# A change to a kernel

A Trainium2 kernel in Tile for eight cores. Each change is traced through the code before it is run; then its result is given, and at the end why.

## The inputs

From the reference program:

~~~python
kernel_name = 'mk_prb_d2_jaxref_r8_ee9512'
~~~

The reference program's inputs, by name, type and shape, before any split over the cores:

~~~text
L0_attn_x: bfloat16 [8, 512, 128]
L0_attn_kernel: bfloat16 [3, 16, 128, 64]
L0_attn_WO: bfloat16 [1, 1024, 128]
L0_ffn_W_r: bfloat16 [128, 128]
L0_ffn_W_k: bfloat16 [128, 128]
L0_ffn_W_v: bfloat16 [128, 128]
L0_ffn_mu_r: bfloat16 [128]
L0_ffn_mu_k: bfloat16 [128]
L1_attn_Wq: bfloat16 [256, 128]
L1_attn_Wk: bfloat16 [256, 128]
L1_attn_Wv: bfloat16 [128, 128]
L1_attn_Wo: bfloat16 [128, 128]
L1_attn_gamma: bfloat16 [16]
L1_attn_beta: bfloat16 [16]
L1_ffn_router_w: bfloat16 [8, 128]
L1_ffn_w1: bfloat16 [8, 128, 512]
L1_ffn_b1: bfloat16 [8, 512]
L1_ffn_w2: bfloat16 [8, 512, 128]
L1_ffn_b2: bfloat16 [8, 128]
~~~

## The kernel

This version passes the check below.

~~~python
import concourse.bass as bass
import concourse.tile as tile
from concourse import mybir
from concourse.masks import make_identity
F32 = mybir.dt.float32
BF = mybir.dt.bfloat16
I32 = mybir.dt.int32
ALU = mybir.AluOpType
ACT = mybir.ActivationFunctionType
AX = mybir.AxisListType
ET = mybir.EngineType
S = 512
C = 128
H0 = 16
D0 = 64
E = 8
HID = 512
CAP = 129
ROUNDS = 7
GUARD = 40.0
FORCE_SAFE = False
def input_shard_spec():
    return {"L0_attn_x": (("core_a", "core_b", "hbm"), None, None)}
class Plan:
    def __init__(self, slots, start, given):
        self.ops, self.slots, self.start, self.given = [], dict(slots), dict(start), dict(given)
    def op(self, eng, dur, fn, needs=(), gives=(), alloc=None, frees=None):
        self.ops.append(dict(eng=eng, dur=dur, fn=fn, needs=tuple(needs), gives=tuple(gives), alloc=alloc, frees=frees, i=len(self.ops)))
    def run(self):
        ops = self.ops
        maker = {t: o for o in ops for t in o["gives"]}
        users = {}
        for o in ops:
            for t in o["needs"]:
                assert t in maker or t in self.given, t
                users.setdefault(t, []).append(o)
        prio = {}
        def rank(o):
            if o["i"] not in prio:
                prio[o["i"]] = o["dur"] + max([rank(u) + 0.2 for t in o["gives"] for u in users.get(t, [])], default=0.0)
            return prio[o["i"]]
        for o in ops:
            rank(o)
        done = {t: (v, None) for t, v in self.given.items()}
        free = dict(self.start)
        avail = {c: [0.0] * n for c, n in self.slots.items()}
        held = {}
        users_ = {}
        for o in ops:
            users_[o["frees"]] = users_.get(o["frees"], 0) + 1
        left = list(ops)
        order = []
        while left:
            best = None
            for o in left:
                if any(t not in done for t in o["needs"]):
                    continue
                t0 = free[o["eng"]]
                for t in o["needs"]:
                    w, e = done[t]
                    t0 = max(t0, w + (0.13 if e == o["eng"] else 0.2))
                if o["alloc"]:
                    a = avail[o["alloc"][0]]
                    if not a:
                        continue
                    t0 = max(t0, min(a))
                key = (round(t0, 1), -prio[o["i"]], o["i"])
                if best is None or key < best[0]:
                    best = (key, t0, o)
            assert best is not None, [o["gives"] for o in left]
            _, t0, o = best
            left.remove(o)
            end = t0 + o["dur"]
            free[o["eng"]] = end
            if o["alloc"]:
                a = avail[o["alloc"][0]]
                a.remove(min(a))
                held[o["alloc"][1]] = o["alloc"][0]
            if o["frees"]:
                users_[o["frees"]] -= 1
                if not users_[o["frees"]]:
                    avail[held.pop(o["frees"])].append(end + 0.2)
            for t in o["gives"]:
                done[t] = (end, o["eng"])
            order.append((t0, o["i"], o))
        order.sort(key=lambda x: x[:2])
        return [o for _, _, o in order]
def kernel(tc, ins, outs):
    nc = tc.nc
    out = outs[0]
    x_in = ins["L0_attn_x"]
    V, A, T, G = nc.vector, nc.scalar, nc.tensor, nc.gpsimd
    with (
        tc.sbuf_pool(name="const", bufs=1) as cp,
        tc.sbuf_pool(name="work", bufs=2) as wp,
        tc.psum_pool(name="psA", bufs=2) as psA,
        tc.psum_pool(name="psM", bufs=4) as psM,
    ):
        def mm():
            return psM.tile([128, 512], F32, name="mm", tag="mm")
        def mmb():
            return psM.tile([128, 512], BF, name="mmb", tag="mm")
        def big():
            return psA.tile([128, 2, 512], F32, name="sc", tag="sc")
        def flat(ap):
            return ap.rearrange("p a b -> p (a b)")
        def col(i, base=0):
            lo_ = base + 256 * (i // 2) + i % 2
            return slice(lo_, lo_ + 255, 2)
        def paired(ap):
            return ap.rearrange("c (h p t) -> c h t p", h=2, t=2)
        x_sb = cp.tile([128, 4, C], BF, name="x_sb")
        ker = ins["L0_attn_kernel"]
        wq = cp.tile([128, H0, D0], BF, name="wq")
        wk = cp.tile([128, H0, D0], BF, name="wk")
        wv = cp.tile([128, H0, D0], BF, name="wv")
        kv = [ker[i].rearrange("h m d -> m h d") for i in range(3)]
        HG = 4
        nc.sync.dma_start(out=x_sb[:].rearrange("p (h t) c -> p h (t c)", h=2), in_=x_in[0].rearrange("(h p t) c -> p h (t c)", h=2, t=2))
        nc.scalar.dma_start(out=wq[:, 0:HG], in_=kv[0][:, 0:HG])
        nc.sync.dma_start(out=wk[:, 0:HG], in_=kv[1][:, 0:HG])
        nc.scalar.dma_start(out=wq[:, HG:], in_=kv[0][:, HG:])
        nc.sync.dma_start(out=wk[:, HG:], in_=kv[1][:, HG:])
        nc.sync.dma_start(out=wv[:, 0:8], in_=kv[2][:, 0:8])
        nc.sync.dma_start(out=wv[:, 8:16], in_=kv[2][:, 8:16])
        wsm = cp.tile([128, 3, C], BF, name="wsm")
        for i, n in enumerate(["L0_ffn_W_r", "L0_ffn_W_k", "L0_ffn_W_v"]):
            nc.sync.dma_start(out=wsm[:, i, :], in_=ins[n][:, :])
        rows = cp.tile([1, 2 * C + 32], BF, name="rows")
        wo0 = cp.tile([128, 8, C], BF, name="wo0")
        wo_v = ins["L0_attn_WO"][0].rearrange("(d j hh) m -> hh d j m", j=8, hh=2)
        for hh in range(2):
            nc.sync.dma_start(out=wo0[64 * hh:64 * hh + 64, :, :], in_=wo_v[hh])
        w1qk = cp.tile([128, 4, C], BF, name="w1qk")
        nc.sync.dma_start(out=w1qk[:, 0:2, :], in_=ins["L1_attn_Wq"].rearrange("(i p) c -> p i c", p=128))
        nc.sync.dma_start(out=w1qk[:, 2:4, :], in_=ins["L1_attn_Wk"].rearrange("(i p) c -> p i c", p=128))
        w1vo = cp.tile([128, 2, C], BF, name="w1vo")
        nc.sync.dma_start(out=w1vo[:, 0, :], in_=ins["L1_attn_Wv"][:, :])
        nc.sync.dma_start(out=w1vo[:, 1, :], in_=ins["L1_attn_Wo"][:, :])
        rw = cp.tile([E, C], BF, name="rw")
        nc.sync.dma_start(out=rw[:], in_=ins["L1_ffn_router_w"][:, :])
        w1 = cp.tile([128, E, HID], BF, name="w1")
        hT = cp.tile([128, E, 4, S], BF, name="hT")
        w1b = hT[:].rearrange("p e k s -> p (e k s)")[:, 0:E * HID].rearrange("p (e h) -> p e h", e=E)
        w1_v = ins["L1_ffn_w1"].rearrange("e d h -> d e h")
        nc.sync.dma_start(out=w1[:], in_=w1_v)
        nc.sync.dma_start(out=w1b, in_=w1_v[127:128].to_broadcast([128, E, HID]))
        w2 = cp.tile([128, E, 4, C], BF, name="w2")
        nc.sync.dma_start(out=w2[:], in_=ins["L1_ffn_w2"].rearrange("e (k p) d -> p e k d", p=128))
        b2p = cp.tile([128, C], BF, name="b2p")
        ms = tc.manual_schedule(engines={ET.PE, ET.Activation, ET.DVE, ET.Pool})
        ms.__enter__()
        ident = cp.tile([128, 128], BF, name="ident")
        make_identity(nc, ident[:])
        nhalf = cp.tile([128, 4], F32, name="nhalf")
        G.memset(nhalf[:], -0.5)
        dum = cp.tile([1, 1], F32, name="dum")
        G.memset(dum[:], 0.0)
        onesf = cp.tile([128, 128], F32, name="onesf")
        G.memset(onesf[:], 1.0)
        xnT = cp.tile([128, S + 2], BF, name="xnT")
        G.memset(xnT[:, 0:2], 0.0)
        ones1 = cp.tile([1, 1], BF, name="ones1")
        identf = cp.tile([128, 128], F32, name="identf")
        bd = cp.tile([128, 8, 16], BF, name="bd")
        bdf = flat(bd[:])
        cent = cp.tile([128, 128], BF, name="cent")
        par = cp.tile([128, 2], F32, name="par")
        wide = cp.tile([128, 8], F32, name="wide")
        jst = cp.tile([128, ROUNDS], F32, name="jst")
        jv = cp.tile([128, 1], F32, name="jv")
        ii = cp.tile([128, 1], I32, name="ii")
        m127 = cp.tile([128, 2], F32, name="m127")
        G.memset(bd[:], 1.0)
        G.affine_select(out=bd[:], in_=bd[:], pattern=[[-16, 8], [0, 16]], compare_op=ALU.is_ge, fill=0.0, base=0, channel_multiplier=1)
        G.affine_select(out=bd[:], in_=bd[:], pattern=[[16, 8], [0, 16]], compare_op=ALU.is_ge, fill=0.0, base=15, channel_multiplier=-1)
        G.iota(ii[:], pattern=[[0, 1]], base=0, channel_multiplier=1)
        ssq = cp.tile([128, 2, 2], F32, name="ssq")
        safe = cp.tile([128, 3], F32, name="safe")
        lim = -1.0 if FORCE_SAFE else 2.0 * GUARD * 65536.0 / 128.0
        def sumsq(grp):
            hs = slice(0, HG) if grp == 0 else slice(HG, H0)
            n = (HG if grp == 0 else H0 - HG) * D0
            for i, w in enumerate([wq, wk]):
                junk = wp.tile([128, 1024], BF, name="junk", tag="junk")
                A.activation(out=junk[:, 0:n], in_=flat(w[:, hs]), func=ACT.Square, accum_out=ssq[:, grp, i:i + 1])
        def guard(grp):
            p = mm()
            for i in range(2):
                T.matmul(p[:, 0:1], lhsT=onesf[:], rhs=ssq[:, grp, i:i + 1], start=(i == 0), stop=(i == 1))
            V.tensor_scalar(out=safe[:, grp:grp + 1], in0=p[:, 0:1], scalar1=lim, scalar2=None, op0=ALU.is_lt)
        def both():
            V.tensor_tensor(out=safe[:, 2:3], in0=safe[:, 0:1], in1=safe[:, 1:2], op=ALU.mult)
        sumsq(0)
        def ln_stats(src, n, pow_now=True):
            st = wp.tile([128, 4, 6], F32, name="st")
            mv = wp.tile([128, 4, 2], F32, name="mv")
            for t in range(n):
                V.bn_stats(out=st[:, t, :], in_=src[t])
            for t in range(n):
                V.bn_aggr(out=mv[:, t, :], in_=st[:, t, :])
            ve = wp.tile([128, 4], F32, name="ve")
            V.tensor_scalar(out=ve[:, 0:n], in0=mv[:, 0:n, 1], scalar1=1e-5, scalar2=None, op0=ALU.add)
            rs = wp.tile([128, 4], F32, name="rs")
            if not pow_now:
                return mv, rs, ve
            G.tensor_tensor(out=rs[:, 0:n], in0=ve[:, 0:n], in1=nhalf[:, 0:n], op=ALU.pow)
            return mv, rs
        def ln_apply(src, n, mv, rs, xn):
            for t in range(n):
                V.tensor_scalar(out=xn[:, t, :], in0=src[t], scalar1=mv[:, t, 0:1], scalar2=rs[:, t:t + 1], op0=ALU.subtract, op1=ALU.mult)
        wqs = cp.tile([128, H0, D0], BF, name="wqs")
        def fold_q(eng, grp, hs):
            eng.tensor_scalar(out=flat(wqs[:, hs]), in0=flat(wq[:, hs]), scalar1=safe[:, grp:grp + 1], scalar2=None, op0=ALU.mult)
        def dve_consts():
            V.scalar_tensor_tensor(out=cent[:], in0=bdf, scalar=-1.0 / 16, in1=ident[:], op0=ALU.mult, op1=ALU.add)
            V.tensor_copy(out=wide[:], in_=bd[:, :, 0])
            for o in range(2):
                V.tensor_reduce(out=par[:, o:o + 1], in_=wide[:, o:8:2], axis=AX.X, op=ALU.add)
            V.tensor_scalar(out=ii[:], in0=ii[:], scalar1=15, scalar2=None, op0=ALU.bitwise_and)
            V.tensor_copy(out=jv[:], in_=ii[:])
            V.tensor_scalar(out=jv[:], in0=jv[:], scalar1=1.0, scalar2=None, op0=ALU.add)
            for r in range(ROUNDS):
                V.tensor_scalar(out=jst[:, r:r + 1], in0=jv[:], scalar1=float(16.0 ** -(r + 1)), scalar2=None, op0=ALU.mult)
        src0 = [x_sb[:, t, :] for t in range(4)]
        mv0, rs0 = ln_stats(src0, 4)
        dve_consts()
        guard(0)
        fold_q(V, 0, slice(0, HG))
        nc.gpsimd.dma_start(out=rows[:, 0:C], in_=ins["L0_ffn_mu_r"][None, :])
        nc.gpsimd.dma_start(out=rows[:, C:2 * C], in_=ins["L0_ffn_mu_k"][None, :])
        nc.gpsimd.dma_start(out=rows[:, 2 * C:2 * C + 16], in_=ins["L1_attn_gamma"][None, :])
        nc.gpsimd.dma_start(out=rows[:, 2 * C + 16:2 * C + 32], in_=ins["L1_attn_beta"][None, :])
        xn = cp.tile([128, 4, C], BF, name="xn0")
        ln_apply(src0, 4, mv0, rs0, xn)
        sumsq(1)
        tp = mmb()
        for t in range(4):
            T.transpose(tp[:, 128 * t:128 * t + 128], xn[:, t, :], ident[:])
        V.tensor_copy(out=paired(xnT[:, 2:2 + S]), in_=tp[:].rearrange("c (h t p) -> c h t p", h=2, t=2))
        xcur = xnT[:, 2:2 + S]
        SC = 1.0 / (D0 * D0 * H0)
        v_sb = cp.tile([128, 4, H0, D0 + 1], BF, name="v_sb")
        G.memset(v_sb[:, :, :, D0:D0 + 1], 1.0)
        qT = cp.tile([128, 8, S], BF, name="qT")
        kT = cp.tile([128, 8, S], BF, name="kT")
        attnT = cp.tile([128, 8, S], BF, name="attnT")
        pend = []
        later = []
        def projq(j):
            p = mm()
            T.matmul(p[:], lhsT=flat(wqs[:, 2 * j:2 * j + 2, :]), rhs=xcur, start=True, stop=True)
            pend.append(lambda: V.tensor_copy(out=qT[:, j, :], in_=p[:]))
        def projk(j):
            p = mm()
            T.matmul(p[:], lhsT=flat(wk[:, 2 * j:2 * j + 2, :]), rhs=xcur, start=True, stop=True)
            pend.append(lambda: (A.copy if j < 2 else V.tensor_copy)(out=kT[:, j, :], in_=p[:]))
        def projv(half, kt):
            p = mm()
            T.matmul(p[:], lhsT=xnT[:, 2 + 128 * kt:2 + 128 * kt + 128], rhs=flat(wv[:, 8 * half:8 * half + 8, :]), start=True, stop=True)
            pend.append(lambda: V.tensor_copy(out=v_sb[:, kt, 8 * half:8 * half + 8, 0:D0], in_=p[:].rearrange("p (a b) -> p a b", a=8)))
        def copies():
            while pend:
                pend.pop(0)()
        units = [(j, h) for j in range(4) for h in range(2)] + [(j, 0) for j in range(4, 8)] + [(j, 1) for j in range(4, 8)]
        eTs, aps, scs = {}, {}, {}
        def score(u, c):
            j, half = units[u]
            sc = big()
            for w in range(2):
                kt = 2 * c + w
                for hh in range(2):
                    lo = 64 * hh
                    T.matmul(sc[:, hh, 256 * w:256 * w + 256], lhsT=kT[lo:lo + 64, j, 128 * kt:128 * kt + 128], rhs=qT[lo:lo + 64, j, 256 * half:256 * half + 256], start=True, stop=True)
            scs[u, c] = sc
        def expo(u, c):
            if c == 0:
                eTs[u] = wp.tile([128, 2, 2, 512], BF, name="eT", tag="eT", bufs=3)
            A.activation(out=eTs[u][:, c], in_=scs.pop((u, c))[:], func=ACT.Exp, scale=SC)
        xt = {}
        def av_pe(u):
            j, half = units[u]
            eT = eTs.pop(u)
            a = mm()
            xt[u] = a
            for hh in range(2):
                for qt in range(2):
                    o = 65 * (2 * hh + qt)
                    for kt in range(4):
                        lo = 256 * (kt % 2) + 128 * qt
                        T.matmul(a[:, o:o + 65], lhsT=eT[:, kt // 2, hh, lo:lo + 128], rhs=v_sb[:, kt, 2 * j + hh, :], start=(kt == 0), stop=(kt == 3))
        def av_norm(u):
            av4 = xt[u][:, 0:260].rearrange("p (h q c) -> p h q c", h=2, q=2)
            rec = wp.tile([128, 2, 2], F32, name="rec", tag="rec")
            V.reciprocal(out=rec[:], in_=av4[:, :, :, D0])
            ap = wp.tile([128, 2, 2 * D0], BF, name="ap", tag="ap", bufs=3)
            V.tensor_tensor(out=ap[:].rearrange("p q (h d) -> p h q d", h=2), in0=av4[:, :, :, 0:D0], in1=rec[:].unsqueeze(3).to_broadcast([128, 2, 2, D0]), op=ALU.mult)
            aps[u] = ap
        tps = {}
        def tp_pe(u):
            ap = aps.pop(u)
            t_ = mmb()[:, 0:256]
            for q in range(2):
                T.transpose(t_[:, 128 * q:128 * q + 128], ap[:, q, :], ident[:])
            tps[u] = t_
        def tp_copy(u):
            j, half = units[u]
            V.tensor_copy(out=attnT[:, j, 256 * half:256 * half + 256], in_=tps.pop(u))
        xr = cp.tile([128, 4, C], F32, name="xr")
        v1 = cp.tile([128, 4, 16, 9], BF, name="v1")
        wos = cp.tile([128, 8, C], BF, name="wos")
        def fold_o():
            G.tensor_scalar(out=flat(wos[:]), in0=flat(wo0[:]), scalar1=safe[:, 2:3], scalar2=None, op0=ALU.mult)
        def pool_consts():
            G.memset(ones1[:], 1.0)
            G.tensor_copy(out=xr[:], in_=x_sb[:])
            make_identity(nc, identf[:])
            G.memset(m127[:], 1.0)
            G.affine_select(out=m127[:, 0:1], in_=m127[:, 0:1], pattern=[[0, 1]], compare_op=ALU.is_ge, fill=0.0, base=126, channel_multiplier=-1)
            G.affine_select(out=m127[:, 1:2], in_=m127[:, 1:2], pattern=[[0, 1]], compare_op=ALU.is_ge, fill=0.0, base=-127, channel_multiplier=1)
            G.memset(v1[:, :, :, 8:9], 1.0)
            G.memset(b2p[:], 0.0)
            for e in range(E):
                nc.gpsimd.dma_start(out=b2p[16 * e:16 * e + 1, :], in_=ins["L1_ffn_b2"][e:e + 1, :])
            for e in range(E):
                G.tensor_tensor(out=w1[:, e, :], in0=w1[:, e, :], in1=w1b[:, e, :], op=ALU.subtract)
            nc.gpsimd.dma_start(out=w1[127:128, :, :], in_=ins["L1_ffn_b1"][None, :, :])
        cols = cp.tile([128, 4], F32, name="cols")
        grow = cp.tile([1, 2, 8, 16], BF, name="grow")
        gb = cp.tile([128, 2, 2], F32, name="gb")
        om = cp.tile([128, 2], F32, name="om")
        mur, muk, gam, bet = (cols[:, i:i + 1] for i in range(4))
        def columns():
            for i in range(2):
                V.tensor_copy(out=grow[:, i], in_=rows[:, 2 * C + 16 * i:2 * C + 16 * i + 16].unsqueeze(1).to_broadcast([1, 8, 16]))
            p = mm()
            for i, r in enumerate([rows[:, 0:C], rows[:, C:2 * C], flat(grow[:, 0]), flat(grow[:, 1])]):
                T.matmul(p[:, i:i + 1], lhsT=r, rhs=ones1[:], start=True, stop=True)
            V.tensor_copy(out=cols[:], in_=p[:, 0:4])
            for o in range(2):
                V.tensor_scalar(out=gb[:, o, :], in0=cols[:, 2:4], scalar1=par[:, o:o + 1], scalar2=None, op0=ALU.mult)
            V.tensor_scalar(out=om[:], in0=cols[:, 0:2], scalar1=-1.0, scalar2=1.0, op0=ALU.mult, op1=ALU.add)
        wrT = cp.tile([128, 2, C], BF, name="wrT")
        wkT = cp.tile([128, 2, C], BF, name="wkT")
        wvT = cp.tile([128, C], BF, name="wvT")
        def ffn_weights():
            t_ = mmb()
            for i in range(3):
                T.transpose(t_[:, 128 * i:128 * i + 128], wsm[:, i, :], ident[:])
            for i, (mu, w) in enumerate([(mur, wrT), (muk, wkT)]):
                V.tensor_scalar(out=w[:, 0, :], in0=t_[:, 128 * i:128 * i + 128], scalar1=mu, scalar2=None, op0=ALU.mult)
                V.tensor_scalar(out=w[:, 1, :], in0=t_[:, 128 * i:128 * i + 128], scalar1=om[:, i:i + 1], scalar2=None, op0=ALU.mult)
            V.tensor_scalar(out=wvT[:], in0=t_[:, 256:384], scalar1=0.5, scalar2=None, op0=ALU.mult)
        th = cp.tile([128, 512], F32, name="th")
        kr = cp.tile([128, 512], BF, name="kr")
        ka = cp.tile([128, 512], BF, name="ka")
        resid = cp.tile([128, 512], F32, name="resid")
        def ffn_r():
            zp = mm()
            for t in range(4):
                T.matmul(zp[:, 128 * t:128 * t + 128], lhsT=xnT[:, col(t, 2)], rhs=wrT[:, 0, :], start=True, stop=False)
                T.matmul(zp[:, 128 * t:128 * t + 128], lhsT=xnT[:, col(t, 1)], rhs=wrT[:, 1, :], start=False, stop=True)
            later.append(lambda: A.activation(out=th[:], in_=zp[:], func=ACT.Tanh, scale=0.5))
        def ffn_k():
            kp = mm()
            T.matmul(kp[:], lhsT=wkT[:, 0, :], rhs=xcur, start=True, stop=False)
            T.matmul(kp[:], lhsT=wkT[:, 1, :], rhs=xnT[:, 1:1 + S], start=False, stop=True)
            V.tensor_scalar(out=kr[:], in0=kp[:], scalar1=0.0, scalar2=None, op0=ALU.max)
            G.tensor_tensor(out=ka[:], in0=kr[:], in1=kr[:], op=ALU.mult)
        def ffn_v():
            vp = mm()
            for t in range(4):
                T.matmul(vp[:, 128 * t:128 * t + 128], lhsT=ka[:, col(t)], rhs=wvT[:], start=True, stop=True)
            V.scalar_tensor_tensor(out=resid[:], in0=th[:], scalar=1.0, in1=vp[:], op0=ALU.add, op1=ALU.mult)
        w1qkT = cp.tile([128, 4 * C], BF, name="w1qkT")
        wvo = cp.tile([128, 264], BF, name="wvo")
        def l1_weights_a():
            p = mm()
            for i in range(4):
                T.matmul(p[:, 128 * i:128 * i + 128], lhsT=w1qk[:, i, :], rhs=cent[:], start=True, stop=True)
            V.tensor_copy(out=w1qkT[:], in_=p[:])
        def l1_weights_b():
            t_ = mmb()
            for i in range(2):
                T.transpose(t_[:, 128 * i:128 * i + 128], w1vo[:, i, :], ident[:])
            T.transpose(t_[:, 256:264], rw[:], ident[0:8, 0:8])
            V.tensor_copy(out=wvo[:], in_=t_[:, 0:264])
        flag = cp.tile([1, 1], I32, name="flag")
        def set_flag():
            V.tensor_scalar(out=flag[:], in0=safe[0:1, 2:3], scalar1=-1.0, scalar2=1.0, op0=ALU.mult, op1=ALU.add)
        def fallback(fv):
            wqf = wq[:].rearrange("p a b -> p (a b)")
            wkf = wk[:].rearrange("p a b -> p (a b)")
            wof = wo0[:].rearrange("p a b -> p (a b)")
            xrf = xr[:].rearrange("p a b -> p (a b)")
            with tc.If(fv == 1, preferred_fallthrough_block=False):
                xp = wp.tile([128, 2, 2, 128], BF, name="xp", bufs=1)
                V.tensor_copy(out=xp[:], in_=paired(xcur))
                p = mm()
                pb = p[:].bitcast(BF)
                with tc.For_i(0, 8 * 128, 128) as woff, tc.For_i(0, S, 128) as toff:
                    ws = wp.tile([128, 4, 128], BF, name="ws", bufs=1)
                    for i, w in enumerate([wqf, wkf, wof]):
                        V.tensor_copy(out=ws[:, i, :], in_=w[:, bass.ds(woff, 128)])
                    xs = wp.tile([128, 128], BF, name="xs", bufs=1)
                    V.tensor_copy(out=xs[:], in_=xp[:].rearrange("c h t p -> c (h t p)")[:, bass.ds(toff, 128)])
                    vs = wp.tile([128, 4, 2 * (D0 + 1)], BF, name="vs", bufs=1)
                    V.tensor_copy(out=vs[:], in_=v_sb[:].rearrange("p k h c -> p k (h c)")[:, :, bass.ds((woff // 128) * (2 * (D0 + 1)), 2 * (D0 + 1))])
                    T.matmul(p[:], lhsT=ws[:, 1, :], rhs=xcur, start=True, stop=True)
                    ks = wp.tile([128, S], BF, name="ks", bufs=1)
                    V.tensor_copy(out=ks[:], in_=p[:])
                    T.matmul(p[:, 0:128], lhsT=ws[:, 0, :], rhs=xs[:], start=True, stop=True)
                    qs = wp.tile([128, 128], BF, name="qs", bufs=1)
                    V.tensor_copy(out=qs[:], in_=p[:, 0:128])
                    aps_ = wp.tile([128, 2 * D0], BF, name="aps", bufs=1)
                    for hh in range(2):
                        lo_ = 64 * hh
                        T.matmul(p[:], lhsT=qs[lo_:lo_ + 64, :], rhs=ks[lo_:lo_ + 64, :], start=True, stop=True)
                        mx = wp.tile([128, 1], F32, name="mx", bufs=1)
                        V.tensor_reduce(out=mx[:], in_=p[:], axis=AX.X, op=ALU.max)
                        V.tensor_scalar(out=mx[:], in0=mx[:], scalar1=-SC, scalar2=None, op0=ALU.mult)
                        pe = wp.tile([128, S], BF, name="pe", bufs=1)
                        A.activation(out=pe[:], in_=p[:], func=ACT.Exp, scale=SC, bias=mx[:])
                        for kt in range(4):
                            T.transpose(pb[:, 128 * kt:128 * kt + 128], pe[:, 128 * kt:128 * kt + 128], ident[:])
                        pT = wp.tile([128, S], BF, name="pT", bufs=1)
                        V.tensor_copy(out=pT[:], in_=pb[:, 0:512])
                        for kt in range(4):
                            T.matmul(p[:, 0:65], lhsT=pT[:, 128 * kt:128 * kt + 128], rhs=vs[:, kt, 65 * hh:65 * hh + 65], start=(kt == 0), stop=(kt == 3))
                        rec = wp.tile([128, 1], F32, name="recs", bufs=1)
                        V.reciprocal(out=rec[:], in_=p[:, 64:65])
                        V.tensor_scalar(out=aps_[:, lo_:lo_ + 64], in0=p[:, 0:64], scalar1=rec[:], scalar2=None, op0=ALU.mult)
                    T.transpose(pb[:, 0:128], aps_[:], ident[:])
                    aT = wp.tile([128, 128], BF, name="aT", bufs=1)
                    V.tensor_copy(out=aT[:], in_=pb[:, 0:128])
                    T.matmul(p[:, 0:128], lhsT=aT[:], rhs=ws[:, 2, :], start=True, stop=True)
                    V.tensor_tensor(out=xrf[:, bass.ds(toff, 128)], in0=xrf[:, bass.ds(toff, 128)], in1=p[:, 0:128], op=ALU.add)
        x1 = cp.tile([128, 4, C], F32, name="x1")
        x2T = cp.tile([128, S], BF, name="x2T")
        x2o = cp.tile([128, S], BF, name="x2o")
        xn2 = cp.tile([128, 4, C], BF, name="xn2")
        pr = cp.tile([128, S], F32, name="pr")
        qn = cp.tile([128, 2, 2, S], BF, name="qn")
        kn = cp.tile([128, 2, S], BF, name="kn")
        yat = cp.tile([128, 4, 128], BF, name="yat")
        yT = cp.tile([128, S], BF, name="yT")
        lnst = {}
        def cs(h):
            return slice(256 * h, 256 * h + 256)
        def base(h):
            G.tensor_tensor(out=flat(xr[:, 2 * h:2 * h + 2]), in0=resid[:, cs(h)], in1=flat(xr[:, 2 * h:2 * h + 2]), op=ALU.add)
        wop = {}
        def wo_mm(h, js):
            if h not in wop:
                wop[h] = mm()
            op = wop[h]
            for t in range(2):
                for j in js:
                    T.matmul(op[:, 128 * t:128 * t + 128], lhsT=attnT[:, j, col(2 * h + t)], rhs=wos[:, j, :], start=(j == 0 and t == 0), stop=(j == 7 and t == 1))
        def wo_add(h):
            V.tensor_tensor(out=flat(x1[:, 2 * h:2 * h + 2]), in0=flat(xr[:, 2 * h:2 * h + 2]), in1=wop[h][:, 0:256], op=ALU.add)
            lnst[h] = ln_stats([x1[:, 2 * h + t, :] for t in range(2)], 2, pow_now=h == 0)
        def l1_norm(h):
            ln_apply([x1[:, 2 * h + t, :] for t in range(2)], 2, *lnst[h][:2], xn2[:, 2 * h:2 * h + 2])
        def ln_pow(h):
            _, rs, ve = lnst[h]
            G.tensor_tensor(out=rs[:, 0:2], in0=ve[:, 0:2], in1=nhalf[:, 0:2], op=ALU.pow)
        def x2_pe(h):
            t_ = mmb()
            for t in range(2):
                T.transpose(t_[:, 128 * t:128 * t + 128], xn2[:, 2 * h + t, :], ident[:])
            return t_
        def x2_dve(h, w, t_):
            tv = t_[:, 0:256].rearrange("c (t p) -> c t p", t=2)
            if w == "T":
                V.tensor_copy(out=x2T[:, cs(h)].rearrange("c (p t) -> c t p", t=2), in_=tv)
            else:
                V.tensor_scalar(out=x2o[:, cs(h)].rearrange("c (p t) -> c t p", t=2), in0=tv, scalar1=m127[:, 0:1], scalar2=m127[:, 1:2], op0=ALU.mult, op1=ALU.add)
        lgs = []
        def router_pe():
            lp = mm()
            for t in range(4):
                T.matmul(lp[:, 8 * t:8 * t + 8], lhsT=x2T[:, 128 * t:128 * t + 128], rhs=wvo[:, 256:264], start=True, stop=True)
            return lp
        def router_max(lp):
            lpv = lp[:, 0:32].rearrange("p (t e) -> p t e", t=4)
            mx4 = wp.tile([128, 4], F32, name="mx4")
            V.tensor_reduce(out=mx4[:], in_=lpv, axis=AX.X, op=ALU.max)
            lg = wp.tile([128, 4, E], F32, name="lg")
            V.tensor_tensor(out=lg[:], in0=lpv, in1=mx4[:].unsqueeze(2).to_broadcast([128, 4, E]), op=ALU.subtract)
            lgs.append(lg)
        def router_tanh():
            A.activation(out=lgs[0][:], in_=lgs[0][:], func=ACT.Tanh, scale=0.5)
        def l1_router2():
            lg = lgs[0]
            rd = wp.tile([128, 4, E], F32, name="rd")
            V.tensor_scalar(out=rd[:], in0=lg[:], scalar1=-1.0, scalar2=1.0, op0=ALU.mult, op1=ALU.add)
            V.reciprocal(out=rd[:], in_=rd[:])
            V.scalar_tensor_tensor(out=lg[:], in0=lg[:], scalar=1.0, in1=rd[:], op0=ALU.add, op1=ALU.mult)
            sm = wp.tile([128, 4], F32, name="sm")
            V.tensor_reduce(out=sm[:], in_=lg[:], axis=AX.X, op=ALU.add)
            V.reciprocal(out=sm[:], in_=sm[:])
            prb = wp.tile([128, 4, E, 16], F32, name="prb")
            V.tensor_tensor(out=prb[:], in0=lg[:].unsqueeze(3).to_broadcast([128, 4, E, 16]), in1=sm[:].unsqueeze(2).unsqueeze(3).to_broadcast([128, 4, E, 16]), op=ALU.mult)
            lgs.append(prb)
        def pr_pe():
            prb = lgs[1]
            pp = mm()
            for t in range(4):
                T.transpose(pp[:, 128 * t:128 * t + 128], flat(prb[:, t]), identf[:])
            return pp
        qsq = cp.tile([128, 2, 2, 512], BF, name="qsq")
        qkn = cp.tile([128, 2, 2, 512], BF, name="qkn")
        va = cp.tile([128, 2, 64], F32, name="va")
        yy = cp.tile([128, 2, 64], F32, name="yy")
        t1 = cp.tile([128, 2, 64], F32, name="t1")
        def qk_pe(h, t):
            p = mm()
            c0 = 256 * h + 128 * t
            T.matmul(p[:], lhsT=x2T[:, c0:c0 + 128], rhs=w1qkT[:], start=True, stop=True)
            return p
        def qk_sq(h, t, p):
            A.activation(out=qsq[:, h, t], in_=p[:], func=ACT.Square, scale=0.25)
        def qk_red(h, t):
            V.tensor_reduce(out=va[:, h, 32 * t:32 * t + 32], in_=qsq[:, h, t].rearrange("p (g f) -> p g f", f=16), axis=AX.X, op=ALU.add)
        def qk_seed(h):
            V.tensor_scalar(out=va[:, h], in0=va[:, h], scalar1=1e-5, scalar2=None, op0=ALU.add)
            V.tensor_scalar(out=t1[:, h].bitcast(I32), in0=va[:, h].bitcast(I32), scalar1=1, scalar2=None, op0=ALU.arith_shift_right)
        def qk_newton(h):
            y_, t_, v_ = yy[:, h], t1[:, h], va[:, h]
            G.tensor_scalar(out=y_.bitcast(I32), in0=t_.bitcast(I32), scalar1=-1.0, scalar2=float(0x5F3759DF), op0=ALU.mult, op1=ALU.add)
            for _ in range(2):
                G.tensor_tensor(out=t_, in0=y_, in1=y_, op=ALU.mult)
                G.tensor_tensor(out=t_, in0=t_, in1=v_, op=ALU.mult)
                G.tensor_scalar(out=t_, in0=t_, scalar1=-0.5, scalar2=1.5, op0=ALU.mult, op1=ALU.add)
                G.tensor_tensor(out=y_, in0=y_, in1=t_, op=ALU.mult)
        def qk_norm(h, t, p):
            V.tensor_tensor(out=qkn[:, h, t].rearrange("p (g f) -> p g f", f=16), in0=p[:].rearrange("p (g f) -> p g f", f=16), in1=yy[:, h, 32 * t:32 * t + 32].unsqueeze(2).to_broadcast([128, 32, 16]), op=ALU.mult)
        def qk_tr(h, z):
            t_ = mmb()
            tv = t_[:].rearrange("p (i t c) -> p i t c", i=2, t=2)
            for i in range(2):
                for t in range(2):
                    T.transpose(tv[:, i, t, :], qkn[:, h, t, 256 * z + 128 * i:256 * z + 128 * i + 128], ident[:])
            return t_
        def qk_aff(h, z, t_):
            tf = t_[:].rearrange("p (i c) -> p i c", i=2)
            if z == 0:
                for o in range(2):
                    V.tensor_scalar(out=qn[:, :, o, cs(h)], in0=tf, scalar1=gb[:, o, 0:1], scalar2=gb[:, o, 1:2], op0=ALU.mult, op1=ALU.add)
            else:
                V.tensor_scalar(out=kn[:, :, cs(h)], in0=tf, scalar1=gam, scalar2=bet, op0=ALU.mult, op1=ALU.add)
        def v_pe(h):
            p = mm()
            for t in range(2):
                T.matmul(p[:, 128 * t:128 * t + 128], lhsT=x2T[:, 256 * h + 128 * t:256 * h + 128 * t + 128], rhs=wvo[:, 0:128], start=True, stop=True)
            return p
        def v_dve(h, p):
            V.tensor_copy(out=v1[:, 2 * h:2 * h + 2, :, 0:8], in_=p[:, 0:256].rearrange("p (t n d) -> p t n d", t=2, n=16))
        def expert_pe(e, h):
            p = big()
            pv = p[:].rearrange("p a (b c) -> p (a b) c", b=2)
            for k in range(4):
                T.matmul(pv[:, k, :], lhsT=w1[:, e, 128 * k:128 * k + 128], rhs=x2o[:, cs(h)], start=True, stop=True)
            return pv
        def expert_act(e, h, pv):
            A.activation(out=hT[:, e, :, cs(h)], in_=pv, func=ACT.Gelu)
        sqs = {}
        def sq_pe(h, hf, gp, kind):
            t0 = 2 * h
            if kind == "d":
                n, blocks = 256, [(0, t0, t0, 1), (128, t0 + 1, t0 + 1, 1)]
            elif kind == "l":
                n, blocks = 128, [(0, t0, t0 + 1, 1)]
            else:
                n, blocks = 256, [(0, kind, t0, 2)]
            p = big()
            for o in range(2):
                for col, st, q0, nq in blocks:
                    for w in range(2):
                        r0 = 32 * (2 * gp + w)
                        T.matmul(p[:, w, o * n + col:o * n + col + 128 * nq], lhsT=kn[r0:r0 + 32, hf, 128 * st:128 * st + 128], rhs=qn[r0:r0 + 32, hf, o, 128 * q0:128 * (q0 + nq)], start=True, stop=True)
            return p
        def sq_act(h, hf, gp, kind, p):
            n = 128 if kind == "l" else 256
            s_ = wp.tile([128, 2, 2, n], BF, name="s%s" % kind, tag="s%s" % kind, bufs=3)
            A.activation(out=s_[:].rearrange("p a b c -> p a (b c)"), in_=p[:, :, 0:2 * n], func=ACT.Square, scale=0.25)
            sqs[h, hf, gp, kind] = s_
        def sq_mask(h, hf, gp):
            sv = sqs[h, hf, gp, "d"][:].rearrange("p a b (t c) -> p (a b t) c", c=128)
            G.affine_select(out=sv, in_=sv, pattern=[[0, 8], [1, 128]], compare_op=ALU.is_ge, fill=0.0, base=0, channel_multiplier=-1)
        def sqav(h, hf, gp, a):
            t0 = 2 * h
            d, l_ = sqs[h, hf, gp, "d"], sqs[h, hf, gp, "l"]
            for w in range(2):
                for o in range(2):
                    hd = 8 * hf + 2 * (2 * gp + w) + o
                    for t in range(2):
                        for st in range(t0 + t + 1):
                            if st < t0:
                                l = sqs[h, hf, gp, st][:, w, o, 128 * t:128 * t + 128]
                            elif st == t0 + t:
                                l = d[:, w, o, 128 * t:128 * t + 128]
                            else:
                                l = l_[:, w, o, :]
                            T.matmul(a[:, t, hd, :], lhsT=l, rhs=v1[:, st, hd, :], start=(st == 0), stop=(st == t0 + t))
        def avtile():
            return mm()[:, 0:288].rearrange("p (t n c) -> p t n c", t=2, n=16)
        def attn_norm(h, a):
            den = wp.tile([128, 2, 16], F32, name="den")
            V.tensor_scalar(out=den[:], in0=a[:, :, :, 8], scalar1=1e-5, scalar2=None, op0=ALU.add)
            V.reciprocal(out=den[:], in_=den[:])
            V.tensor_tensor(out=yat[:, 2 * h:2 * h + 2].rearrange("p t (n d) -> p t n d", d=8), in0=a[:, :, :, 0:8], in1=den[:].unsqueeze(3).to_broadcast([128, 2, 16, 8]), op=ALU.mult)
        def yt_pe(h):
            t_ = mmb()
            for t in range(2):
                T.transpose(t_[:, 128 * t:128 * t + 128], yat[:, 2 * h + t], ident[:])
            return t_
        def yt_dve(h, t_):
            V.tensor_copy(out=yT[:, cs(h)], in_=t_[:, 0:256])
        lo = cp.tile([128, 1], F32, name="lo")
        thr = cp.tile([128, 1], F32, name="thr")
        cmpj = cp.tile([128, S], BF, name="cmpj")
        def search_cmp(r):
            t_ = jst[:, 0:1] if r == 0 else thr[:]
            cnt = wp.tile([128, 1], F32, name="cnt")
            V.tensor_scalar(out=cmpj[:], in0=pr[:], scalar1=t_, scalar2=0.0, op0=ALU.is_ge, op1=ALU.add, accum_out=cnt[:])
            ind = wp.tile([128, 1], BF, name="ind", bufs=ROUNDS)
            V.tensor_scalar(out=ind[:], in0=cnt[:], scalar1=float(CAP) - 0.5, scalar2=float(16.0 ** -(r + 1)), op0=ALU.is_ge, op1=ALU.mult)
            return ind
        def search_pe(r, n, inds):
            for i in range(r + 1):
                T.matmul(n[:, r:r + 1], lhsT=bdf, rhs=inds[i][:], start=(i == 0), stop=(i == r))
        def search_upd(r, n):
            if r + 1 < ROUNDS:
                V.tensor_tensor(out=thr[:], in0=n[:, r:r + 1], in1=jst[:, r + 1:r + 2], op=ALU.add)
            else:
                V.tensor_copy(out=lo[:], in_=n[:, r:r + 1])
        gT = cp.tile([128, S], BF, name="gT")
        gt = cp.tile([128, 4, E], F32, name="gt")
        def gates_g():
            V.scalar_tensor_tensor(out=gT[:], in0=pr[:], scalar=lo[:], in1=pr[:], op0=ALU.is_ge, op1=ALU.mult)
        def gates_pe():
            t_ = mmb()
            for t in range(4):
                T.transpose(t_[:, 128 * t:128 * t + 128], gT[:, col(t)], ident[:])
            return t_
        def gates_dve(t_):
            V.tensor_copy(out=gt[:], in_=t_[:].rearrange("p (t e j) -> p t e j", t=4, e=8)[:, :, :, 0])
        mine = cp.tile([128, 4, C], BF, name="mine")
        def ao_pe(h):
            p = mm()
            for t in range(2):
                T.matmul(p[:, 128 * t:128 * t + 128], lhsT=yT[:, col(2 * h + t)], rhs=wvo[:, 128:256], start=True, stop=False)
                T.matmul(p[:, 128 * t:128 * t + 128], lhsT=gT[:, col(2 * h + t)], rhs=b2p[:], start=False, stop=True)
            return p
        def ao_dve(h, p):
            x1h = flat(x1[:, 2 * h:2 * h + 2])
            V.tensor_tensor(out=x1h, in0=p[:, 0:256], in1=x1h, op=ALU.add)
        def y_pe(h, e):
            p = mm()
            for t in range(2):
                for k in range(4):
                    T.matmul(p[:, 128 * t:128 * t + 128], lhsT=hT[:, e, k, col(2 * h + t)], rhs=w2[:, e, k, :], start=(k == 0), stop=(k == 3))
            return p
        def y_dve(h, e, p):
            for t in range(2):
                dst = mine if e == E - 1 else x1
                V.scalar_tensor_tensor(out=dst[:, 2 * h + t, :], in0=p[:, 128 * t:128 * t + 128], scalar=gt[:, 2 * h + t, e:e + 1], in1=x1[:, 2 * h + t, :], op0=ALU.mult, op1=ALU.add)
        def gather(h, eng):
            every = cp.tile([128, 8, 2 * C], BF, name="every%d" % h)
            with tc.collective(replica_groups=[list(range(8))], shared_outs=[every[:]], sems=1) as cc:
                (recv,) = cc.sems
                cc.remote_dma_broadcast_einops(every[:], flat(mine[:, 2 * h:2 * h + 2]), remote_sem=recv, repeat="R p f -> S p R f")
                cc.wait_inc(recv, 16, acquire=[every[:]])
            ov = out.rearrange("r (h p t) c -> h p r (t c)", h=2, t=2)[h]
            for r in range(0, 8, 2):
                eng(r).dma_start(out=ov[:, r:r + 2], in_=every[:, r:r + 2])
        for j in range(2):
            projq(j)
            projk(j)
        copies()
        score(0, 0)
        score(0, 1)
        for kt in range(2):
            projv(0, kt)
        copies()
        def guard1():
            guard(1)
            both()
            set_flag()
            fold_q(V, 1, slice(HG, 8))
            fold_q(G, 1, slice(8, H0))
            pool_consts()
        def q(j):
            return lambda: projq(j)
        def k(j):
            return lambda: projk(j)
        def v(kt):
            return lambda: projv(1, kt)
        fills = {
            0: [lambda: projv(0, 2), lambda: projv(0, 3)],
            1: [q(2)],
            2: [k(2), v(0)],
            3: [q(3), columns],
            4: [k(3), v(1)],
            5: [q(4), v(2)],
            6: [k(4), q(5)],
            7: [k(5), v(3)],
            8: [q(6), k(6)],
            9: [q(7), k(7)],
            10: [ffn_weights, fold_o],
            11: [ffn_r, ffn_k],
            12: [ffn_v, lambda: base(0), lambda: base(1), lambda: wo_mm(0, range(0, 3))],
            13: [l1_weights_a, lambda: wo_mm(0, range(3, 7))],
            14: [l1_weights_b],
        }
        for u in range(16):
            if u == 11:
                fv = nc.values_load(flag[0:1, 0:1], min_val=0, max_val=1)
                fallback(fv)
            expo(u, 0)
            if u > 0:
                score(u, 1)
            expo(u, 1)
            while later:
                later.pop()()
            if u == 14:
                wo_mm(0, range(7, 8))
                wo_add(0)
            if u == 1:
                score(2, 0)
            if u == 15:
                break
            if u > 0:
                av_pe(u - 1)
            if u != 1 and u + 1 < 16:
                score(u + 1, 0)
            if u >= 12:
                tp_pe(u - 2)
                tp_copy(u - 2)
            for f in fills.get(u, []):
                f()
            if 2 <= u < 12:
                tp_pe(u - 2)
            if u >= 1:
                av_norm(u - 1)
            copies()
            if u == 0:
                guard1()
            if 2 <= u < 12:
                tp_copy(u - 2)
        A.activation(out=dum[:], in_=dum[:], func=ACT.Gelu)
        P = Plan(
            slots={"mm": 4, "big": 2},
            start={"PE": 0.3, "ACT": 2.8, "DVE": 0.1, "POOL": 0.9},
            given={"exp14": 0.0, "exp15": 1.44, "ap13": 0.0, "rs0": 0.9},
        )
        st = {}
        def pe(dur, fn, **k):
            P.op("PE", dur, fn, **k)
        def act(dur, fn, **k):
            P.op("ACT", dur, fn, **k)
        def dve(dur, fn, **k):
            P.op("DVE", dur, fn, **k)
        def pool(dur, fn, **k):
            P.op("POOL", dur, fn, **k)
        def put(key, fn):
            def f():
                st[key] = fn()
            return f
        dve(0.52, lambda: l1_norm(0), needs=["rs0"], gives=["xn2_0"])
        for h in range(2):
            pe(0.13, put(("x2", h), lambda h=h: x2_pe(h)), needs=["xn2_%d" % h], gives=["x2p%d" % h], alloc=("mm", "x2%d" % h))
            dve(0.33, lambda h=h: x2_dve(h, "T", st["x2", h]), needs=["x2p%d" % h], gives=["x2T%d" % h], frees="x2%d" % h)
            dve(0.45, lambda h=h: x2_dve(h, "o", st["x2", h]), needs=["x2p%d" % h], gives=["x2o%d" % h], frees="x2%d" % h)
        for u in (14, 15):
            pe(0.53, lambda u=u: av_pe(u), needs=["exp%d" % u], gives=["avp%d" % u], alloc=("mm", "av%d" % u))
            dve(0.56, lambda u=u: av_norm(u), needs=["avp%d" % u], gives=["ap%d" % u], frees="av%d" % u)
        for u in (13, 14, 15):
            pe(0.13, lambda u=u: tp_pe(u), needs=["ap%d" % u], gives=["tpp%d" % u], alloc=("mm", "tp%d" % u))
            dve(0.2, lambda u=u: tp_copy(u), needs=["tpp%d" % u], gives=["at%d" % u], frees="tp%d" % u)
        pe(0.95, lambda: wo_mm(1, range(7)), needs=["at13", "at14"], gives=["woa"], alloc=("mm", "wo"))
        pe(0.15, lambda: wo_mm(1, range(7, 8)), needs=["woa", "at15"], gives=["wob"])
        dve(1.27, lambda: wo_add(1), needs=["wob"], gives=["st1"], frees="wo")
        pool(0.66, lambda: ln_pow(1), needs=["st1"], gives=["rs1"])
        dve(0.52, lambda: l1_norm(1), needs=["rs1"], gives=["xn2_1"])
        pe(0.1, put("lp", lambda: router_pe()), needs=["x2T0", "x2T1"], gives=["lpp"], alloc=("mm", "lp"))
        dve(0.35, lambda: router_max(st["lp"]), needs=["lpp"], gives=["lg"], frees="lp")
        act(0.12, lambda: router_tanh(), needs=["lg"], gives=["tnh"])
        dve(1.89, lambda: l1_router2(), needs=["tnh"], gives=["prb"])
        pe(0.6, put("pp", lambda: pr_pe()), needs=["prb"], gives=["ppp"], alloc=("mm", "pp"))
        dve(0.6, lambda: V.tensor_copy(out=pr[:], in_=st["pp"][:]), needs=["ppp"], gives=["thr0"], frees="pp")
        for r in range(ROUNDS):
            dve(0.86, put(("ind", r), lambda r=r: search_cmp(r)), needs=["thr%d" % r], gives=["ind%d" % r])
            def sp(r=r):
                if r == 0:
                    st["n"] = mm()
                search_pe(r, st["n"], [st["ind", i] for i in range(r + 1)])
            pe(0.05, sp, needs=["ind%d" % r], gives=["n%d" % r], alloc=("mm", "n") if r == 0 else None)
            dve(0.1, lambda r=r: search_upd(r, st["n"]), needs=["n%d" % r], gives=["thr%d" % (r + 1)], frees="n" if r == ROUNDS - 1 else None)
        dve(0.66, lambda: gates_g(), needs=["thr%d" % ROUNDS], gives=["gT"])
        pe(0.3, put("gp", lambda: gates_pe()), needs=["gT"], gives=["gtp"], alloc=("mm", "gp"))
        dve(0.1, lambda: gates_dve(st["gp"]), needs=["gtp"], gives=["gt"], frees="gp")
        for h in range(2):
            for t in range(2):
                pe(0.27, put(("qk", h, t), lambda h=h, t=t: qk_pe(h, t)), needs=["x2T%d" % h], gives=["qkp%d%d" % (h, t)], alloc=("mm", "qk%d%d" % (h, t)))
                act(0.48, lambda h=h, t=t: qk_sq(h, t, st["qk", h, t]), needs=["qkp%d%d" % (h, t)], gives=["sq%d%d" % (h, t)])
                dve(0.6, lambda h=h, t=t: qk_red(h, t), needs=["sq%d%d" % (h, t)], gives=["va%d%d" % (h, t)])
            dve(0.33, lambda h=h: qk_seed(h), needs=["va%d0" % h, "va%d1" % h], gives=["seed%d" % h])
            pool(3.1, lambda h=h: qk_newton(h), needs=["seed%d" % h], gives=["yy%d" % h])
            for t in range(2):
                dve(0.6, lambda h=h, t=t: qk_norm(h, t, st["qk", h, t]), needs=["yy%d" % h], gives=["qkn%d%d" % (h, t)], frees="qk%d%d" % (h, t))
            for z in range(2):
                pe(0.3, put(("qo", h, z), lambda h=h, z=z: qk_tr(h, z)), needs=["qkn%d0" % h, "qkn%d1" % h], gives=["qop%d%d" % (h, z)], alloc=("mm", "qo%d%d" % (h, z)))
                dve(0.92 if z == 0 else 0.46, lambda h=h, z=z: qk_aff(h, z, st["qo", h, z]), needs=["qop%d%d" % (h, z)], gives=["qo%d%d" % (h, z)], frees="qo%d%d" % (h, z))
            pe(0.15, put(("v", h), lambda h=h: v_pe(h)), needs=["x2T%d" % h], gives=["vp%d" % h], alloc=("mm", "v%d" % h))
            dve(0.33, lambda h=h: v_dve(h, st["v", h]), needs=["vp%d" % h], gives=["v%d" % h], frees="v%d" % h)
        for h in range(2):
            for e in range(E):
                k_ = "%d_%d" % (h, e)
                pe(0.55, put(("g", h, e), lambda h=h, e=e: expert_pe(e, h)), needs=["x2o%d" % h], gives=["gp" + k_], alloc=("big", "g" + k_))
                act(0.91, lambda h=h, e=e: expert_act(e, h, st["g", h, e]), needs=["gp" + k_], gives=["ge" + k_], frees="g" + k_)
        blocks = [(hf, gp) for hf in range(2) for gp in range(2)]
        for h in range(2):
            kinds = ["d"] + list(range(2 * h)) + ["l"]
            for i, b in enumerate(blocks):
                kd = ["qo%d0" % h, "qo%d1" % h] + (["qo01"] if h else [])
                if h:
                    kd.append("sqav0_%d" % i)
                for kind in kinds:
                    n_ = "%d_%d_%s" % (h, i, kind)
                    pe(0.2 if kind == "l" else 0.33, put(("s", h, b, kind), lambda h=h, b=b, kind=kind: sq_pe(h, *b, kind)), needs=kd if kind in ("d", "l") or h == 0 else kd, gives=["sp" + n_], alloc=("big", "s" + n_))
                    act(0.48 if kind == "l" else 0.91, lambda h=h, b=b, kind=kind: sq_act(h, *b, kind, st["s", h, b, kind]), needs=["sp" + n_], gives=["sa" + n_], frees="s" + n_)
                pool(1.04, lambda h=h, b=b: sq_mask(h, *b), needs=["sa%d_%d_d" % (h, i)], gives=["sm%d_%d" % (h, i)])
                def av_f(h=h, b=b, i=i):
                    if i == 0:
                        st["a", h] = avtile()
                    sqav(h, *b, st["a", h])
                pe(0.4 if h == 0 else 0.85, av_f, needs=["sm%d_%d" % (h, i), "v0", "v%d" % h] + ["sa%d_%d_%s" % (h, i, k) for k in kinds] + (["sqav%d_%d" % (h, i - 1)] if i else []), gives=["sqav%d_%d" % (h, i)], alloc=("mm", "a%d" % h) if i == 0 else None)
            dve(0.97, lambda h=h: attn_norm(h, st["a", h]), needs=["sqav%d_3" % h], gives=["yat%d" % h], frees="a%d" % h)
            pe(0.2, put(("yt", h), lambda h=h: yt_pe(h)), needs=["yat%d" % h], gives=["ytp%d" % h], alloc=("mm", "yt%d" % h))
            dve(0.2, lambda h=h: yt_dve(h, st["yt", h]), needs=["ytp%d" % h], gives=["yT%d" % h], frees="yt%d" % h)
            pe(0.3, put(("ao", h), lambda h=h: ao_pe(h)), needs=["yT%d" % h, "gT"], gives=["aop%d" % h], alloc=("mm", "ao%d" % h))
            dve(0.34, lambda h=h: ao_dve(h, st["ao", h]), needs=["aop%d" % h], gives=["ao%d" % h], frees="ao%d" % h)
            for e in range(E):
                k_ = "%d_%d" % (h, e)
                pe(0.65, put(("y", h, e), lambda h=h, e=e: y_pe(h, e)), needs=["ge" + k_, "gt"], gives=["yp" + k_], alloc=("mm", "y" + k_))
                dve(0.53, lambda h=h, e=e: y_dve(h, e, st["y", h, e]), needs=["yp" + k_] + (["ao%d" % h] + ["y%d_%d" % (h, q_) for q_ in range(E - 1)] if e == E - 1 else []), gives=["y" + k_], frees="y" + k_)
        pool(3.0, lambda: gather(0, lambda r: nc.sync), needs=["y0_7"], gives=["out0"])
        import json as _j
        _run = P.run()
        for o in P.ops:
            print("OPX " + _j.dumps(dict((k, o[k]) for k in ("i", "eng", "dur", "needs", "gives", "alloc", "frees"))))
        print("CFG " + _j.dumps(dict(slots=P.slots, start=P.start, given=P.given)))
        for o in _run:
            i0 = nc.next_id()
            o["fn"]()
            print("OPT %d %d %d" % (o["i"], i0, nc.next_id()))
        gather(1, lambda r: nc.scalar if r % 4 else nc.sync)
        ms.__exit__(None, None, None)
~~~

## The check

Each version is built for the chip and then run in the instruction-level simulator with its race detector on. The run must end, and the outputs must be finite and agree with the reference within bounds. A version can fail by a data race, a semaphore race, a deadlock, NaN or inf, wrong values, a read of memory that it has not written, or a refusal by the build. The simulator fills memory that was never written with NaN and refuses most reads of bytes that still belong to an earlier tile. Tile gives a tile its slot at its first write; tiles of one tag take their slots in the order in which the code first writes them, while other ready work may be reordered; a deadlock over slots is found when the kernel is built.

## Change 1, to the kernel above

~~~diff
--- before.py
+++ after.py
@@ -19,6 +19,15 @@
 ROUNDS = 7
 GUARD = 40.0
 FORCE_SAFE = False
+ORDER = [
+    11, 7, 12, 0, 8, 9, 1, 10, 13, 14, 2, 15, 17, 16, 3, 18, 52, 19, 90, 53, 55, 91, 84, 54, 20, 56, 86, 85, 21, 57, 87, 4, 98, 5, 58, 99, 22, 94, 23,
+    59, 6, 68, 24, 95, 92, 25, 71, 69, 100, 93, 70, 101, 104, 60, 72, 61, 26, 105, 73, 96, 27, 97, 102, 74, 62, 28, 103, 75, 88, 63, 89, 29, 110, 30,
+    111, 31, 64, 108, 65, 109, 32, 33, 34, 118, 119, 128, 77, 129, 35, 116, 36, 76, 66, 117, 132, 37, 122, 80, 123, 78, 67, 120, 38, 136, 39, 40, 137,
+    124, 126, 82, 125, 106, 79, 41, 107, 134, 42, 43, 121, 135, 127, 81, 130, 44, 131, 45, 138, 177, 46, 171, 178, 133, 172, 83, 47, 185, 48, 49, 139,
+    186, 179, 181, 50, 182, 51, 165, 140, 151, 166, 189, 145, 152, 197, 146, 175, 198, 149, 176, 191, 150, 206, 192, 147, 187, 199, 148, 161, 188,
+    212, 162, 114, 213, 216, 115, 207, 169, 208, 217, 167, 209, 195, 168, 153, 196, 155, 163, 156, 173, 164, 141, 157, 142, 154, 174, 159, 158, 143,
+    183, 144, 193, 184, 160, 170, 222, 194, 180, 190, 200, 112, 201, 214, 113, 210, 215, 202, 218, 203, 211, 204, 220, 219, 205, 221
+]
 def input_shard_spec():
     return {"L0_attn_x": (("core_a", "core_b", "hbm"), None, None)}
 class Plan:
@@ -28,6 +37,8 @@
         self.ops.append(dict(eng=eng, dur=dur, fn=fn, needs=tuple(needs), gives=tuple(gives), alloc=alloc, frees=frees, i=len(self.ops)))
     def run(self):
         ops = self.ops
+        if len(ORDER) == len(ops):
+            return [ops[i] for i in ORDER]
         maker = {t: o for o in ops for t in o["gives"]}
         users = {}
         for o in ops:
@@ -583,11 +594,15 @@
             return p
         def sq_act(h, hf, gp, kind, p):
             n = 128 if kind == "l" else 256
-            s_ = wp.tile([128, 2, 2, n], BF, name="s%s" % kind, tag="s%s" % kind, bufs=3)
-            A.activation(out=s_[:].rearrange("p a b c -> p a (b c)"), in_=p[:, :, 0:2 * n], func=ACT.Square, scale=0.25)
+            if kind in (0, 1):
+                i = 2 * (2 * hf + gp)
+                s_ = (qT, kT)[kind][:, i:i + 2, :].rearrange("p a (b c) -> p a b c", b=2)
+            else:
+                s_ = wp.tile([128, 2, 2, n], BF, name="s%s" % kind, tag="s%s" % kind, bufs=8)[:]
+            A.activation(out=s_.rearrange("p a b c -> p a (b c)"), in_=p[:, :, 0:2 * n], func=ACT.Square, scale=0.25)
             sqs[h, hf, gp, kind] = s_
         def sq_mask(h, hf, gp):
-            sv = sqs[h, hf, gp, "d"][:].rearrange("p a b (t c) -> p (a b t) c", c=128)
+            sv = sqs[h, hf, gp, "d"].rearrange("p a b (t c) -> p (a b t) c", c=128)
             G.affine_select(out=sv, in_=sv, pattern=[[0, 8], [1, 128]], compare_op=ALU.is_ge, fill=0.0, base=0, channel_multiplier=-1)
         def sqav(h, hf, gp, a):
             t0 = 2 * h
~~~

### Trace

1. The diff by hunk.
 - `ORDER`: a constant list of op indices.
 - `run()`: returns `[ops[i] for i in ORDER]` when the lengths agree. This touches PE, ACT, DVE and Pool issue order, and the first-write order of tags `mm` (4 one-bank slots) and `sc` (2 two-bank slots).
 - `sq_act`: kinds 0 and 1 go into slices of `qT` and `kT`; tags `sd` and `sl` go from 3 to 8 bufs; tags `s0` and `s1` vanish; `sqs` now holds access patterns.
 - `sq_mask`: drops one `[:]`.

2. Does the list apply? Ops number as follows: 0 l1_norm; 1–6 x2; 7–10 av; 11–16 tp; 17–21 wo and norm; 22–27 router; 28–48 search; 49–51 gates; 52–67 and 68–83 qk/v; 84–115 experts. Half 0 squares take 4×6, 116–139; 140–144 follow, then y 145–160. Half 1 squares take 4×10, 161–200; then 201–205, y 206–221 and gather 222. That is 223 ops. The lines of `ORDER` hold 39+35+33+32+29+29+26 = 223 entries, so the list is used. The walk in steps 3 to 5 meets each op once.

3. Does any op run before its `needs`? This matters because `put` fills `st` at emission, and Tile derives dependencies from emission order.
 - Start: 11, 7, 12, 0, 8, 9, 1, 10, 13. tp14 (13) follows av_norm 14 (8). woa (17) follows 12 and 14; wob (18) follows 16. 20 follows 19, 21 follows 20, 4 follows 21.
 - Middle: 118 is the first score of half 0, after 63 and 65. Av block 121 follows mask 120, v copy 67, and 117, 119. 127, 133 and 139 follow in turn, each after its mask (126, 132, 138).
 - Half 1: 177 comes after 79, 81 and 127; 185 after 133; 165 after 121; 197 after 139. 170 follows 169, 162, 164, 166, 168 and 83. 180, 190 and 200 follow with all four squares and the mask of their blocks.
 - End: 160 comes after 144 and all of 146…158; 222 after 160; 221 after 205 and 219.
 Every read has its producer emitted earlier.

4. Can the `mm` slots run out? Everything before the plan has been read: `wo_add(0)` and `av_norm(13)` are emitted in trip 14. Live sets along `ORDER`:
 - After 17: x2_0, tp15, wo (3). 16 and 3 leave wo; 52 adds qk00; 19 frees wo.
 - After 22: qk00, qk01, x2_1, lp (4). 23 and 6 leave two; 68 and 71 make four; 60 and 61 leave two; 26 makes three; 27 leaves two.
 - After 62: three; 63 frees. 29 adds n; 64 makes four; 65 frees.
 - 77 and 76 leave n. 66, 80 and 78 give n, v0, qo11, qo10 (4). 67 frees v0 before 82 makes four again. 79 frees qo10 before 121 allocates a0: n, qo11, v1, a0 (4).
 - 81, 83 and 48 leave a0. Afterwards the maximum is three, for instance y0_4, yt0, y0_6 at 157, or y1_6, ao1, y1_7 at 220.
 The count never passes four, and each freeing reader is emitted before the write that needs its slot. Emission is thus itself an order in which everything can execute, so no slot cycle exists.

5. Can `sc` run out? Pairs live: 84/86, then 85 before 98; 92/100, then 93; 177/171, then 178; 197/175, then 198; 187/161, then 188; 167/195, then 168; 163/173, then 164; 183/193, then 184. Never three. Six PSUM slots still use 4 + 2×2 = 8 banks, 16 KiB per partition.

6. Are `qT` and `kT` dead when kinds 0 and 1 land there? Their readers are the matmuls in `score`; the last is `score(15, 1)`, in trip 15 before the plan. `fallback` reads `wq`, `wk`, `wo0`, `xcur`, `v_sb` and `xr`, not `qT` or `kT`. The first overwrite is op 186, `kT[:, 4:6, :]`, an ACT write after PE reads. Engines are unordered without semaphores, but both sides go through the same tile, so Tile tracks the write-after-read. No printed later line reads q or k through these names.

7. Do the slices overlap or mis-shape? `i = 2 * (2 * hf + gp)` gives 0, 2, 4, 6; each slice is [128, 2, 512], the four are disjoint, and kinds 0 and 1 use different tensors. Splitting 512 into 2×256 gives [128, w, o, 256]; the activation regroups to [128, 2, 512] against `p[:, :, 0:512]`, equal. `sqav` reads `[:, w, o, 128*t:...]`, 128 contiguous bf16 columns, legal as a stationary operand. Half 0 has kinds d and l only, so each slice is written once and then read.

8. Do the access patterns replace tiles everywhere? `sqs[...]` is used in `sq_mask` (rearranged directly) and `sqav` (indexed). The string kinds "d" and "l" do not match `(0, 1)`. `bufs=8` meets exactly 8 tiles each of `sd` and `sl`, so the early half 1 squares wait for no release.

9. Does SBUF still fit? `sd` is 2048 B and `sl` 1024 B. Before: 3×(3×2048+1024) = 21504; after: 8×3072 = 24576; growth 3072 B. The const pool, at 32-byte rounding: up to `b2p` 61760; up to `safe` 64960; up to `attnT` 100928; up to `om` 106784; up to `flag` 115808; up to `yT` 131168; up to `mine` 144160; both `every` tiles 152352. Work tags without squares: junk 4096, eT 12288, ap 1536, prb 4096, fallback tiles about 7264, small ones about 1632, together 30912. Total 152352 + 30912 + 24576 = 207840 B. The Trainium skill gives about 208 KiB usable, 212992 B. About 5,000 B remain; it fits, though closely.

10. Pool and the collective: masks 169, 179, 189 and 199 all precede 222, and `ln_pow` and both Newton steps come earlier still. Only `gather(1)` follows, so no Pool work that half 1 needs stands behind the gather's `wait_inc`. Every core emits the same list.

11. Does reordering alter sums? y_dve for e = 3, 0, 2, 1… adds into fp32 `x1`, in-place but on one engine with tracked dependencies; only rounding order changes. Accumulation groups in `sqav` and `search_pe` keep their inner order. In the `n` bank, the `start` of a later column clears bits, not data, by the Trainium skill's PSUM page, and column r is finished before r+1 begins.

12. Weighing: no fault was found. The riskiest new access is the square written into `kT` and `qT`, closed by `score(15, 1)` being their last reader and a tracked access to the same tile. SBUF is about 5 KiB short of full. The version is expected to pass.

Verdict before the run: it passes the check (chance of passing: 88 in 100).

### Result

The version passed the check.

## Why change 1 passed

A near version deadlocked:

~~~text
concourse.bass_interp.DeadlockException: Deadlock detected!
Tile sd_2085 (needed by I-2086, InstActivation from kernel.py::598) is waiting for a slot of tag 'sd' (without tag= or offset=, a tile's tag is its name) of pool 'work' (bufs=3); all of that tag's slots are held by sd_1846, sd_1914, sd_2030.
Tile sc_2136 (needed by I-2137, InstMatmult from kernel.py::593) is waiting for a slot of tag 'sc' (without tag= or offset=, a tile's tag is its name) of pool 'psA' (bufs=2); all of that tag's slots are held by sc_2059, sc_2089.
If the tiles on a line above must be live at the same time, raise bufs= for their tag or give some of them another tag.
[cut]
~~~

From that version to this one:

~~~diff
--- before.py
+++ after.py
@@ -595,9 +595,13 @@
         def sq_act(h, hf, gp, kind, p):
             n = 128 if kind == "l" else 256
-            s_ = wp.tile([128, 2, 2, n], BF, name="s%s" % kind, tag="s%s" % kind, bufs=3)
-            A.activation(out=s_[:].rearrange("p a b c -> p a (b c)"), in_=p[:, :, 0:2 * n], func=ACT.Square, scale=0.25)
+            if kind in (0, 1):
+                i = 2 * (2 * hf + gp)
+                s_ = (qT, kT)[kind][:, i:i + 2, :].rearrange("p a (b c) -> p a b c", b=2)
+            else:
+                s_ = wp.tile([128, 2, 2, n], BF, name="s%s" % kind, tag="s%s" % kind, bufs=8)[:]
+            A.activation(out=s_.rearrange("p a b c -> p a (b c)"), in_=p[:, :, 0:2 * n], func=ACT.Square, scale=0.25)
             sqs[h, hf, gp, kind] = s_
         def sq_mask(h, hf, gp):
-            sv = sqs[h, hf, gp, "d"][:].rearrange("p a b (t c) -> p (a b t) c", c=128)
+            sv = sqs[h, hf, gp, "d"].rearrange("p a b (t c) -> p (a b t) c", c=128)
             G.affine_select(out=sv, in_=sv, pattern=[[0, 8], [1, 128]], compare_op=ALU.is_ge, fill=0.0, base=0, channel_multiplier=-1)
         def sqav(h, hf, gp, a):
~~~

The rule comes from the code and the message: a tile keeps its slot until its last reader has run, so the static order may not need a new slot before the reader that frees one where that reader itself waits, directly or behind another op on its engine, for the tile that needs the slot.

`ORDER` starts half 1's squares early. Its diagonal squares are ops 172, 182, 192 and then 162 (block 0). The first three are freed by `sqav` ops 180, 190 and 200, which `ORDER` places on PE behind op 170 (`run()` returns the list without reading `needs`), and op 170 itself reads 162's tile. With three `sd` slots, once half 0's are released, 172, 182 and 192 fill them and 162 can never start.

The near version says this: `sd_2085` waits, and three `sd` tiles hold the slots, likely those three ops' tiles. ACT stops at that activation, so 161's scores and expert op 114's tile likely keep both `sc` slots, and op 167 waits as `sc_2136`.

Only `sq_act`, and the dropped `[:]`, differ. `bufs=8` gives every `sd` and `sl` tile a slot. `sl` needed this too: 178, 198 and 188 come before 168. Kind 1 also needed four places: 186, 166, 176 and 196 precede op 170. The disjoint slices `[:, i:i + 2, :]` of `kT` supply them, and those of `qT` hold kind 0. Both tensors are last read by `score(15, 1)`, emitted earlier.

On a chip. No chip run of this version is shown, and a pass in the simulator leaves that open.

The trace in hindsight. The forecast was right. Step 8 decided it: "`bufs=8` meets exactly 8 tiles each of `sd` and `sl`", so the early squares wait for no release; step 7 supplied the disjoint places for kinds 0 and 1. Recounted: 223 entries in `ORDER`, at most four `mm` and two `sc` tiles, 24576 bytes of squares, 207840 bytes in all with about 5,000 left. Step 10 reasons as if Pool work could be held behind the gather's `wait_inc`: by default that call executes nothing and itself holds no engine, and this core's later accesses to `every` wait for the count. Step 9's total rested on an assumed 32-byte rounding; the pass settles that the pools fit. It also settles the slot doubts of steps 4 and 5. The trace did not name the cycle that three buffers would cause, through op 170.

To carry over. When a fixed issue order starts tiles of one tag early, count how many are first written before the op that frees the first of them, and check whether that op waits for one more; every such tag needs that many slots, separate places whose old readers are emitted earlier, or an order that issues the freeing op sooner.
